# A change to a kernel

A Trainium2 kernel in raw Bass. Each change is traced through the code before it is run; then its result is given, and at the end why.

## The inputs

From the reference program:

~~~python
kernel_name = 'mk_cond_resid_d4_seqx_r8_8c8696'
~~~

The reference program's inputs, by name, type and shape:

~~~text
x: float32 [8, 256, 128]
cond_8: float32 [8, 8]
L0_cond_weight: float32 [8, 128, 128]
L0_cond_mask: float32 [128, 128]
L0_cond_bias: float32 [128]
L1_cond_W_base: float32 [128, 128]
L1_cond_b_base: float32 [128]
L1_cond_As: float32 [8, 16, 128]
L1_cond_Bs: float32 [8, 128, 16]
L2_cond_skill_gate: float32 [8, 128, 512]
L2_cond_skill_up: float32 [8, 128, 512]
L2_cond_skill_down: float32 [8, 512, 128]
L2_cond_shared_gate: float32 [128, 512]
L2_cond_shared_up: float32 [128, 512]
L2_cond_shared_down: float32 [512, 128]
L3_cond_W_up: float32 [8, 256, 128]
L3_cond_b_up: float32 [8, 256]
L3_cond_W_gate: float32 [8, 256, 128]
L3_cond_b_gate: float32 [8, 256]
L3_cond_W_down: float32 [8, 128, 256]
L3_cond_b_down: float32 [8, 128]
~~~

## The kernel

This version passes the check below. Parts that the changes do not touch are left out, as marked.

~~~python
from contextlib import ExitStack
import numpy as np
import concourse.bass as bass
from concourse import mybir
F32 = mybir.dt.float32
F32R = mybir.dt.float32r
I32 = mybir.dt.int32
ALU = mybir.AluOpType
ACT = mybir.ActivationFunctionType
AX_X = mybir.AxisListType.X
P = 128
B, S, D = 8, 256, 128
E = 8
RANK = 16
LORA_SCALE = 32.0 / RANK
I_MOE = 512
H_L3 = 256
TOKENS = B * S
PAIR = 2 * S
PAIRS = B // 2
SLAB = 3 * 256
SLAB_GU = 512
HALVES = I_MOE // 256
SLABS_EXPERTS = E * HALVES
SLABS_L3 = E
SHARED_AT = (SLABS_EXPERTS + SLABS_L3) * SLAB
SLABS = SLABS_EXPERTS + SLABS_L3 + HALVES
MOE_LAYER_SCALE = 1.0 / 12
TBLK = D // RANK
UNITS_SHARED = PAIRS * 4
UNITS_ROUTED = B * 4
PREPS = UNITS_ROUTED + B
R0 = UNITS_SHARED
T0 = UNITS_SHARED + UNITS_ROUTED
W_SLOTS = 4
H_SLOTS = 4
DOWN_LAG = 3
ACC_AT = 2
ACC_BIAS = 2
WARM_UP = 4
GU_DVE = 256
GU_DVE_L3 = 128
DVE_ROUNDS = 2
POOL_SUMS = range(2, 4)
OUT_GROUPS = ((0, 1), (1, 2), (2, 3), (4, 5), (3, 4), (5, 6), (6, 7), (7, 8))
DMA = 16
C_BLOCK = 0
C_DELTA = C_BLOCK + E
C_RANK = C_DELTA + RANK
C_IDENT = C_RANK + E
C_COLS = C_IDENT + P
def build(nc, xT, cond, consts, w_l0, lin, vecs, l0_bias, slabs, outT):
    with ExitStack() as ctx:
        def sb(name, shape, dt=F32):
            return ctx.enter_context(nc.sbuf_tensor(name, shape, dt))
        def bank(name):
            return ctx.enter_context(nc.psum_tensor(name, [P, 512], F32))
        def sem(name):
            return ctx.enter_context(nc.semaphore(name))
        w_all = sb("w_all", [P, SLABS * SLAB])
        x_in = sb("x_in", [P, TOKENS])
        cond_sb = sb("cond_sb", [P, B, E])
        const_sb = sb("const_sb", [P, C_COLS])
        w_l0_sb = sb("w_l0_sb", [P, TBLK, P])
        lin_sb = sb("lin_sb", [P, 4, P])
        bias_row = sb("bias_row", [P, P])
        vec_sb = sb("vec_sb", [P, 2 + 5 * E])
        block_of = const_sb[:, C_BLOCK:C_BLOCK + E]
        delta = const_sb[:, C_DELTA:C_DELTA + RANK]
        rank_e = const_sb[:, C_RANK:C_RANK + E]
        ident = const_sb[:, C_IDENT:C_IDENT + P]
        mask, lora_a, lora_bT, w_baseT = (lin_sb[:, k, :] for k in range(4))
        bias_l0, bias_l1 = vec_sb[:, 0:1], vec_sb[:, 1:2]
        bias_l3 = vec_sb[:, 2:].rearrange("p (k e) -> p k e", e=E)
        cond_blk = sb("cond_blk", [P, B, E])
        cond_row = sb("cond_row", [P, B])
        cond_scaled = sb("cond_scaled", [P, B])
        y_diag = sb("y_diag", [P, B, RANK])
        lora_bw = sb("lora_bw", [P, B, P])
        base_i = sb("base_i", [P, P])
        a_bias_prod = sb("a_bias_prod", [P, P])
        a_bias = sb("a_bias", [P, 1])
        a_bias_y = sb("a_bias_y", [P, B])
# ... lines 84 to 86 left out
        c_b = sb("c_b", [P, B])
        x_res = sb("x_res", [P, TOKENS])
        x_hi = sb("x_hi", [P, TOKENS], F32R)
        x_lo = sb("x_lo", [P, TOKENS], F32R)
        top1 = sb("top1", [P, B])
        shifted = sb("shifted", [P, B, E])
# ... lines 93 to 95 left out
        hit = sb("hit", [P, 2, B, E])
        key = sb("key", [P, B, E])
        first = sb("first", [P, 2, B])
        one_hot = sb("one_hot", [P, 2, B, E])
        rest = sb("rest", [P, B, E])
# ... lines 101 to 110 left out
        sh_hi = sb("sh_hi", [P, HALVES * SLAB], F32R)
        sh_lo = sb("sh_lo", [P, HALVES * SLAB], F32R)
# ... lines 113 to 122 left out
        acc_ps = ctx.enter_context(nc.psum_tensor("acc", [P, 2 * 512], F32))
        spare = [bank("spare0"), bank("spare1")]
        last_gate = [gate_ps[1][:, 0:S], gate_ps[0][:, 0:S]]
        last_up = [up_ps[1][:, 0:S], spare[1][:, 0:S]]
        m_banks = [gate_ps[0], up_ps[0], gate_ps[1], up_ps[1]]
        d_small, d_vecs, d_bias_row, d_lin, d_w_l0, d_w_l0b, d_x, d_experts, d_l3 = (
            sem(n) for n in ("d_small", "d_vecs", "d_bias_row", "d_lin", "d_w_l0", "d_w_l0b", "d_x", "d_experts", "d_l3"))
        d_shared = [sem("d_shared0"), sem("d_shared1")]
        d_out = sem("d_out")
        dve_step, zeros_ready = sem("dve_step"), sem("zeros_ready")
        scaled_ready, bias_prod_ready = sem("scaled_ready"), sem("bias_prod_ready")
        y_ready, bw_ready, bw_ready2 = sem("y_ready"), sem("bw_ready"), sem("bw_ready2")
        w0_sum, lora_sum = sem("w0_sum"), sem("lora_sum")
        w0_ready, r1_ready = sem("w0_ready"), sem("r1_ready")
        m_sum, m_ready = sem("m_sum"), sem("m_ready")
        a_bias_ready, c_sum = sem("a_bias_ready"), sem("c_sum")
        x2_sum, x2_ready, x2_second_ready, x2_hi, x2_lo_first, x2_lo = (
            sem(n) for n in ("x2_sum", "x2_ready", "x2_second_ready", "x2_hi", "x2_lo_first", "x2_lo"))
        shift_ready, exp_ready, table_ready = sem("shift_ready"), sem("exp_ready"), sem("table_ready")
        sh_hi_ready, sh_lo_ready = sem("sh_hi_ready"), sem("sh_lo_ready")
        gate_ready, up_ready = sem("gate_ready"), sem("up_ready")
# ... lines 144 to 146 left out
        acc_read = sem("acc_read")
# ... lines 148 to 152 left out
        def acc(group, n):
            return acc_ps[:, bass.ds((group % 2) * 512, n)]
        def l3_acc(t):
            return (acc(0, S), acc(1, S), spare[0][:, 0:S])[t % 3]
        def slab_of(engine, q):
            return engine.value_load(slab_at[0:1, bass.ds(q, 1)], min_val=0, max_val=SHARED_AT - SLAB)
        def x2_ps(b):
            if b < 2:
                return spare[b][:, 0:S]
            return (acc_ps[:, 512:1024], spare[0], spare[1])[b // 2 - 1][:, (b % 2) * S:(b % 2 + 1) * S]
        def rows(ap, b):
            return ap.unsqueeze(1).to_broadcast([P, b, ap.shape[-1]])
        @block.sync
        def _(sp):
            sp.dma_start(cond_sb[:, :, :], cond.unsqueeze(0).to_broadcast([P, B, E])).then_inc(d_small, DMA)
            sp.dma_start(const_sb[:, :], consts).then_inc(d_small, DMA)
            sp.dma_start(w_l0_sb[:, 0:4, :], w_l0[:, 0:4, :]).then_inc(d_w_l0, DMA)
            sp.dma_start(lin_sb[:, :, :], lin).then_inc(d_lin, DMA)
            sp.dma_start(w_l0_sb[:, 4:8, :], w_l0[:, 4:8, :]).then_inc(d_w_l0b, DMA)
            sp.dma_start(bias_row[:, :], l0_bias.unsqueeze(0).to_broadcast([P, P])).then_inc(d_bias_row, DMA)
            sp.dma_start(vec_sb[:, :], vecs).then_inc(d_vecs, DMA)
            sp.dma_start(x_in[:, :], xT).then_inc(d_x, DMA)
            for k, arrived in enumerate(d_shared):
                at = slice(SHARED_AT + k * SLAB, SHARED_AT + (k + 1) * SLAB)
                sp.dma_start(w_all[:, at], slabs[:, at]).then_inc(arrived, DMA)
            for e in range(E):
                at = slice(e * HALVES * SLAB, (e + 1) * HALVES * SLAB)
                sp.dma_start(w_all[:, at], slabs[:, at]).then_inc(d_experts, DMA)
            for e in range(0, E, 2):
                at = slice((SLABS_EXPERTS + e) * SLAB, (SLABS_EXPERTS + e + 2) * SLAB)
                sp.dma_start(w_all[:, at], slabs[:, at]).then_inc(d_l3, DMA)
            for first_b, after_b in OUT_GROUPS:
                last_b = after_b - 1
                if last_b in POOL_SUMS:
                    sp.wait_ge(summed, last_b - POOL_SUMS[0] + 1)
                else:
                    sp.wait_ge(acc_read, ACC_BIAS + PAIRS + B + last_b + 1)
                at = slice(first_b * S, after_b * S)
                sp.dma_start(outT[:, at], x_in[:, at]).then_inc(d_out, DMA)
            sp.wait_ge(d_out, len(OUT_GROUPS) * DMA)
        @block.tensor
        def _(pe):
            def mm(out, lhsT, rhs, start, stop):
                return nc.tensor.matmul(out, lhsT, rhs, start=start, stop=stop)
            def split_product(out, a_hi, a_lo, b_hi, b_lo, start=True, stop=True):
                mm(out, a_hi, b_hi, start, False)
                mm(out, a_hi, b_lo, False, False)
                return mm(out, a_lo, b_hi, False, stop)
            pe.wait_ge(zeros_ready, 1)
            for _ in range(WARM_UP):
                mm(acc_ps[:, 0:S], zeros[:, 0:P], zeros[:], True, True)
            pe.wait_ge(y_ready, 1)
            for k in range(2):
                pe.wait_ge((d_w_l0, d_w_l0b)[k], DMA)
                for i in range(4):
                    last = mm(spare[k][:, i * P:(i + 1) * P], w_l0_sb[:, 4 * k + i, :],
                              y_diag[:].rearrange("p b t -> p (b t)"), True, True)
                last.then_inc(w0_sum, 1)
                pe.wait_ge((bw_ready, bw_ready2)[k], 1)
                mm(gate_ps[k][:], lora_a, lora_bw[:, 4 * k:4 * k + 4, :].rearrange("p b o -> p (b o)"),
                   True, True).then_inc(lora_sum, 1)
            pe.wait_ge(d_vecs, DMA)
            pe.wait_ge(a_bias_ready, 1)
            mm(acc_ps[:, 0:B], base_i[:], bias_l0.to_broadcast([P, B]), True, False)
            mm(acc_ps[:, 0:B], lora_bT, a_bias_y[:], False, True).then_inc(c_sum, 1)
            def matrix(p):
                pe.wait_ge(r1_ready, p // 2 + 1)
                pe.wait_ge(w0_ready, 2)
                for b in (2 * p, 2 * p + 1):
                    at = (b % 2) * P
                    last = mm(m_banks[p][:, at:at + P], w0_b[:, b, :], r1_b[:, b, :], True, True)
                last.then_inc(m_sum, 1)
            for p in range(3):
                matrix(p)
            pe.wait_ge(d_x, DMA)
            def x2(p):
                pe.wait_ge(m_ready, p + 1)
                if p == 2:
                    pe.wait_ge(x2_ready, 1)
                if p == 3:
                    pe.wait_ge(x2_second_ready, 1)
                for k in range(2):
                    b = 2 * p + k
                    last = mm(x2_ps(b), m_b[:, b, :],
                              x_in[:, b * S:(b + 1) * S], True, True)
                last.then_inc(x2_sum, 1)
            def banks_free(u, first_use):
                if not first_use:
                    pe.wait_ge(act_done, u - 1 if not isinstance(u, int) or u <= T0 + 1 else T0 + 2 * (u - 1 - T0))
                    pe.wait_ge(prod_done, u - 1)
            def shared_up(p, c, first_use=False):
                u = 4 * p + c
                banks_free(u, first_use)
                at = (c // 2) * SLAB + (c % 2) * P
                tok = bass.ds(p * PAIR, PAIR)
                for out, off, done in ((gate_ps[c % 2], 0, gate_ready), (up_ps[c % 2], 256, up_ready)):
                    w = slice(at + off, at + off + P)
                    split_product(out[:], sh_hi[:, w], sh_lo[:, w], x_hi[:, tok], x_lo[:, tok]).then_inc(done, 1)
            def first_shared_up():
                pe.wait_ge(x2_hi, 1)
                parts = ((gate_ps[0], slice(0, P), gate_ready), (up_ps[0], slice(256, 256 + P), up_ready))
                for out, w, _ in parts:
                    mm(out[:], sh_hi[:, w], x_hi[:, 0:PAIR], True, False)
                    mm(out[:], sh_lo[:, w], x_hi[:, 0:PAIR], False, False)
                pe.wait_ge(x2_lo_first, 1)
                for out, w, done in parts:
                    mm(out[:], sh_hi[:, w], x_lo[:, 0:PAIR], False, True).then_inc(done, 1)
            def hidden_split(u):
                pe.wait_ge(h_hi_done, u + 1)
                pe.wait_ge(h_lo_done, u + 1)
            def acc_bank_free(group):
                pe.wait_ge(acc_read, group + 1)
            def shared_down(p, c):
                u = 4 * p + c
# ... lines 267 to 285 left out
            def slab_down(u, q, slot, out, start, stop):
                hidden_split(u)
                pe.wait_ge(wd_hi_done, q + 1)
                pe.wait_ge(wd_lo_done, q + 1)
                for c in range(2):
                    w = slice(SLAB_GU + c * P, SLAB_GU + (c + 1) * P)
                    h = slice(c * S, (c + 1) * S)
                    last = split_product(out, w_hi[:, slot, w], w_lo[:, slot, w],
                                         h_hi[:, slot, h], h_lo[:, slot, h],
                                         start and c == 0, stop and c == 1)
                last.then_inc(down_done, 1)
            def routed_down(b, j):
                if j == 0:
                    acc_bank_free(PAIRS + b)
                slab_down(R0 + 4 * b + j, 4 * b + j, j, acc(b, S), j == 0, j == 3)
            x2(0)
            matrix(3)
            x2(1)
            for c in range(4):
                pe.wait_ge(sh_hi_ready, c // 2 + 1)
                pe.wait_ge(sh_lo_ready, c // 2 + 1)
                if c < 2:
                    pe.wait_ge(m_ready, 2 * (c + 1))
                if c == 0:
# ... lines 310 to 316 left out
            with pe.Fori(1, PAIRS) as p:
                pe.wait_ge(x2_hi, p + 1)
                pe.wait_ge(x2_lo, p)
                for c in range(4):
# ... lines 321 to 353 left out
            def last_down():
                t = B - 1
                pe.wait_ge(acc_read, ACC_BIAS + PAIRS + B + t - 2)
                pe.wait_ge(wd_hi_done, PREPS)
                pe.wait_ge(wd_lo_done, PREPS)
                for c in range(2):
                    pe.wait_ge(h_hi_done, T0 + t + 1 + c)
                    pe.wait_ge(h_lo_done, T0 + t + 1 + c)
                    w = slice(SLAB_GU + c * P, SLAB_GU + (c + 1) * P)
                    h = slice(c * S, (c + 1) * S)
                    last = split_product(l3_acc(t), w_hi[:, t % 4, w], w_lo[:, t % 4, w],
                                         h_hi[:, t % 4, h], h_lo[:, t % 4, h], c == 0, c == 1)
                last.then_inc(down_done, 1)
# ... lines 367 to 379 left out
            last_down()
        @block.scalar
        def _(act):
            act.wait_ge(shift_ready, 1)
            nc.scalar.activation(expd[:], shifted[:], ACT.Exp).then_inc(exp_ready, 1)
            nc.scalar.activation(table_first[:, 0:1], cond_sb[:, 0, 0:1], ACT.Gelu_apprx_tanh)
            def round_shared(k):
                act.wait_ge(d_shared[k], DMA)
                at = slice(k * SLAB, (k + 1) * SLAB)
                nc.scalar.activation(sh_hi[:, at], w_all[:, SHARED_AT + k * SLAB:SHARED_AT + (k + 1) * SLAB],
                                     ACT.Copy).then_inc(sh_hi_ready, 1)
            def x2(p):
                act.wait_ge(x2_sum, p + 1)
                act.wait_ge(acc_read, ACC_BIAS)
                for b in (2 * p, 2 * p + 1) if p else (0,):
                    last = nc.scalar.activation(x_res[:, b * S:(b + 1) * S], x2_ps(b),
                                                ACT.Identity, bias=c_b[:, b:b + 1])
                last.then_inc(x2_ready, 1)
                act.wait_ge(x2_ready, p + 1)
                if p == 0:
                    act.wait_ge(x2_second_ready, 1)
                at = slice(p * PAIR, (p + 1) * PAIR)
                nc.scalar.activation(x_hi[:, at], x_res[:, at], ACT.Copy).then_inc(x2_hi, 1)
            round_shared(0)
            x2(0)
            round_shared(1)
            x2(1)
            def gelu(u, k):
                act.wait_ge(gate_ready, u + 1)
                if not (isinstance(u, int) and u < 2):
                    act.wait_ge(prod_done, u - 1)
                nc.scalar.activation(h_act[:, k, :], gate_ps[k][:], ACT.Gelu_apprx_tanh).then_inc(act_done, 1)
            def round_h(u, slot):
                act.wait_ge(prod_done, u + 1)
                if not (isinstance(u, int) and u < H_SLOTS):
                    act.wait_ge(down_done, u + 1 - H_SLOTS)
                nc.scalar.activation(h_hi[:, slot, :], h_full[:, slot, :], ACT.Copy).then_inc(h_hi_done, 1)
            def round_gate_up(q):
# ... lines 418 to 463 left out
            def add_bias(t):
                act.wait_ge(down_done, T0 + t + 1)
                act.wait_ge(acc_read, ACC_BIAS + PAIRS + B + t)
                nc.scalar.activation(x_in[:, t * S:(t + 1) * S], l3_acc(t), ACT.Identity,
                                     bias=bias_b[:, 4, t:t + 1]).then_inc(acc_read, 1)
# ... lines 469 to 495 left out
            add_bias(3)
            act.wait_ge(down_done, u + 1 - H_SLOTS)
            for c in range(2):
                act.wait_ge(prod_done, u + 1 + c)
                h = slice(c * S, (c + 1) * S)
                nc.scalar.activation(h_hi[:, t % 4, h], h_full[:, t % 4, h], ACT.Copy).then_inc(h_hi_done, 1)
        @block.gpsimd
        def _(pool):
            pool.wait_ge(scaled_ready, 1)
            pool.wait_ge(d_lin, DMA)
            nc.gpsimd.tensor_tensor(lora_bw[:, 4:8], rows(lora_bT, 4),
                                    cond_scaled[:, 4:8].unsqueeze(2).to_broadcast([P, 4, P]),
                                    ALU.mult).then_inc(bw_ready2, 1)
            for k in range(HALVES):
                pool.wait_ge(d_shared[k], DMA)
                at = slice(k * SLAB, (k + 1) * SLAB)
                pool.wait_ge(sh_hi_ready, k + 1)
                nc.gpsimd.tensor_tensor(sh_lo[:, at], w_all[:, SHARED_AT + k * SLAB:SHARED_AT + (k + 1) * SLAB],
                                        sh_hi[:, at].bitcast(F32), ALU.subtract).then_inc(sh_lo_ready, 1)
            for p in range(1, PAIRS):
                pool.wait_ge(x2_hi, p + 1)
                at = slice(p * PAIR, (p + 1) * PAIR)
                nc.gpsimd.tensor_tensor(x_lo[:, at], x_res[:, at], x_hi[:, at].bitcast(F32),
                                        ALU.subtract).then_inc(x2_lo, 1)
            pool.wait_ge(table_ready, 1)
            pool.wait_ge(d_vecs, DMA)
# ... lines 522 to 524 left out
            def lo_down(q, slot):
                at = pool.value_load(slab_at[0:1, bass.ds(q, 1)], min_val=0, max_val=SHARED_AT - SLAB)
                pool.wait_ge(wd_hi_done, q + 1)
                nc.gpsimd.tensor_tensor(w_lo[:, slot, SLAB_GU:], w_all[:, bass.ds(at + SLAB_GU, SLAB - SLAB_GU)],
                                        w_hi[:, slot, SLAB_GU:].bitcast(F32), ALU.subtract).then_inc(wd_lo_done, 1)
# ... lines 530 to 556 left out
            def add_residual(t):
                pool.wait_ge(acc_read, ACC_BIAS + PAIRS + B + t + 1)
                at = slice(t * S, (t + 1) * S)
                nc.gpsimd.tensor_tensor(x_in[:, at], x_in[:, at], x_res[:, at], ALU.add).then_inc(summed, 1)
# ... lines 561 to 570 left out
        def _(dve):
            V = nc.vector
            steps = [0]
            def then(ins):
                steps[0] += 1
                ins.then_inc(dve_step, 1)
                dve.wait_ge(dve_step, steps[0])
            def over_e(ap):
                return ap.unsqueeze(2).to_broadcast([P, B, E])
            def choose():
                then(V.tensor_tensor(hit[:, 0], cond_sb[:], over_e(top1[:]), ALU.is_equal))
                then(V.tensor_tensor(key[:], hit[:, 0], rows(rank_e, B), ALU.mult))
                then(V.tensor_reduce(first[:, 0], key[:], AX_X, ALU.max))
                then(V.tensor_tensor(one_hot[:, 0], rows(rank_e, B), over_e(first[:, 0]), ALU.is_equal))
            def choose_second():
                then(V.scalar_tensor_tensor(rest[:], one_hot[:, 0], -3.0e38, cond_sb[:], ALU.mult, ALU.add))
                then(V.tensor_reduce(top2[:], rest[:], AX_X, ALU.max))
                then(V.tensor_tensor(hit[:, 1], rest[:], over_e(top2[:]), ALU.is_equal))
                then(V.tensor_tensor(key[:], hit[:, 1], rows(rank_e, B), ALU.mult))
                then(V.tensor_reduce(first[:, 1], key[:], AX_X, ALU.max))
                then(V.tensor_tensor(one_hot[:, 1], rows(rank_e, B), over_e(first[:, 1]), ALU.is_equal))
            def weigh():
                dve.wait_ge(exp_ready, 1)
                then(V.tensor_reduce(exp_sum[:], expd[:], AX_X, ALU.add))
                then(V.reciprocal(exp_sum[:], exp_sum[:]))
                then(V.tensor_tensor(probs[:], expd[:], over_e(exp_sum[:]), ALU.mult))
                then(V.tensor_tensor(picked[:].rearrange("p k b e -> p k (b e)"),
                                     one_hot[:].rearrange("p k b e -> p k (b e)"),
                                     rows(probs[:].rearrange("p b e -> p (b e)"), 2), ALU.mult))
                then(V.tensor_reduce(w_pick[:], picked[:], AX_X, ALU.add))
            def normalise():
# ... lines 602 to 605 left out
                then(V.scalar_tensor_tensor(w_route[:].rearrange("p (b k) -> p k b", k=2), w_norm[:],
                                            MOE_LAYER_SCALE, w_part[:], ALU.mult, ALU.add))
            def tabulate():
                table = slab_at[0:1, 0:UNITS_ROUTED].rearrange("p (b k h) -> p k b h", k=2, h=HALVES)
                for k in range(2):
                    for h in range(HALVES):
                        V.tensor_scalar(table[:, k, :, h], first[0:1, k], -float(HALVES * SLAB),
                                        float((E * HALVES + h) * SLAB), ALU.mult, ALU.add)
                V.tensor_scalar(slab_at[0:1, UNITS_ROUTED:], first[0:1, 0], -float(SLAB),
                                float((SLABS_EXPERTS + E) * SLAB), ALU.mult, ALU.add).then_inc(table_ready, 1)
            def choose_biases():
                then(V.tensor_reduce(bias_b[:], bias_prod[:], AX_X, ALU.add))
            V.memset(zeros[:], 0.0).then_inc(zeros_ready, 1)
            dve.wait_ge(d_small, 2 * DMA)
            then(V.tensor_tensor(cond_blk[:], cond_sb[:], rows(block_of, B), ALU.mult))
            then(V.tensor_reduce(cond_row[:], cond_blk[:], AX_X, ALU.add))
            V.tensor_tensor(y_diag[:], cond_row[:].unsqueeze(2).to_broadcast([P, B, RANK]),
                            rows(delta, B), ALU.mult).then_inc(y_ready, 1)
            V.tensor_scalar(cond_scaled[:], cond_row[:], LORA_SCALE, None, ALU.mult).then_inc(scaled_ready, 1)
            then(V.tensor_reduce(top1[:], cond_sb[:], AX_X, ALU.max))
            V.tensor_tensor(shifted[:], cond_sb[:], over_e(top1[:]), ALU.subtract).then_inc(shift_ready, 1)
            choose()
            dve.wait_ge(d_lin, DMA)
            dve.wait_ge(scaled_ready, 1)
            V.tensor_tensor(lora_bw[:, 0:4], rows(lora_bT, 4),
                            cond_scaled[:, 0:4].unsqueeze(2).to_broadcast([P, 4, P]),
                            ALU.mult).then_inc(bw_ready, 1)
            V.tensor_tensor(base_i[:], ident, w_baseT, ALU.add)
            dve.wait_ge(d_bias_row, DMA)
            then(V.tensor_tensor(a_bias_prod[:], lora_a, bias_row[:], ALU.mult))
            then(V.tensor_reduce(a_bias[:], a_bias_prod[:], AX_X, ALU.add))
            V.tensor_scalar(a_bias_y[:], cond_scaled[:], a_bias[:], None, ALU.mult).then_inc(a_bias_ready, 1)
            for k in range(2):
                dve.wait_ge(w0_sum, k + 1)
                kk = slice(4 * k, 4 * k + 4)
                V.tensor_tensor(
                    w0_b[:].rearrange("o b (k t) -> o k b t", t=RANK)[:, kk],
                    spare[k][:].rearrange("o (k b t) -> o k b t", k=4, t=RANK),
                    mask.rearrange("o (k t) -> o k t", t=RANK)[:, kk].unsqueeze(2).to_broadcast([P, 4, B, RANK]),
                    ALU.mult).then_inc(w0_ready, 1)
                dve.wait_ge(lora_sum, k + 1)
                V.tensor_tensor(r1_b[:, 4 * k:4 * k + 4, :], gate_ps[k][:].rearrange("c (b o) -> c b o", b=4),
                                rows(base_i[:], 4), ALU.add).then_inc(r1_ready, 1)
            dve.wait_ge(r1_ready, 2)
            dve.wait_ge(d_vecs, DMA)
            dve.wait_ge(c_sum, 1)
            V.tensor_scalar(c_b[:], acc_ps[:, 0:B], bias_l1, None, ALU.add).then_inc(acc_read, ACC_BIAS)
            for k in range(PAIRS):
                dve.wait_ge(m_sum, k + 1)
                bb = slice(2 * k, 2 * k + 2)
                V.tensor_tensor(m_b[:, bb, :],
                                m_banks[k][:, 0:2 * P].rearrange("c (b o) -> c b o", b=2),
                                r1_b[:, bb, :], ALU.add).then_inc(m_ready, 1)
                if k == 1:
                    dve.wait_ge(x2_sum, 1)
                    V.tensor_scalar(x_res[:, S:2 * S], x2_ps(1), c_b[:, 1:2], None,
                                    ALU.add).then_inc(x2_second_ready, 1)
                if k == 2:
                    dve.wait_ge(x2_hi, 1)
                    V.tensor_tensor(x_lo[:, 0:PAIR], x_res[:, 0:PAIR], x_hi[:, 0:PAIR].bitcast(F32),
                                    ALU.subtract).then_inc(x2_lo_first, 1)
            choose_second()
            tabulate()
            def lo_h(u, slot):
                dve.wait_ge(h_hi_done, u + 1)
                V.tensor_tensor(h_lo[:, slot, :], h_full[:, slot, :], h_hi[:, slot, :].bitcast(F32),
                                ALU.subtract).then_inc(h_lo_done, 1)
            def full_slot_free(u):
                if not (isinstance(u, int) and u < H_SLOTS):
                    dve.wait_ge(h_lo_done, u + 1 - H_SLOTS)
            def product(u, slot, weight=None):
                k = slot % 2
                full_slot_free(u)
                dve.wait_ge(act_done, u + 1)
                dve.wait_ge(up_ready, u + 1)
                if weight is None:
                    ins = V.tensor_tensor(h_full[:, slot, :], h_act[:, k, :], up_ps[k][:], ALU.mult)
                else:
                    ins = V.scalar_tensor_tensor(h_full[:, slot, :], h_act[:, k, :], weight, up_ps[k][:],
                                                 ALU.mult, ALU.mult)
                ins.then_inc(prod_done, 1)
# ... lines 687 to 691 left out
            def round_x3(b):
                dve.wait_ge(acc_read, ACC_BIAS + PAIRS + b + 1)
                at = bass.ds(b * S, S)
                V.tensor_copy(x_hi[:, at], x_res[:, at]).then_inc(x3_hi, 1)
            def lo_gate_up(q, slot, at=None, split=GU_DVE):
                if at is None:
                    at = slab_of(dve, q)
                dve.wait_ge(gu_hi_done, q + 1)
                V.tensor_tensor(w_lo[:, slot, 0:split], w_all[:, bass.ds(at, split)],
                                w_hi[:, slot, 0:split].bitcast(F32), ALU.subtract).then_inc(gu_lo_done, 1)
            product(0, 0)
            weigh()
            for c in range(1, 4):
                product(c, c)
                lo_h(c - 1, c - 1)
            def shared_pair(p, last):
                for c in range(4):
                    u = 4 * p + c
                    product(u, c)
                    lo_h(u - 1, (c - 1) % 4)
                    if last and c == 0:
                        normalise()
                    if last and c == 3:
                        dve.wait_ge(bias_prod_ready, 5)
                        choose_biases()
                    if c == ACC_AT:
                        add_acc(p - 1, PAIR, 4 * p)
                    if last and c >= 1:
                        lo_gate_up(c - 1, c - 1)
# ... lines 721 to 748 left out
            def l3_slab(q):
                if q not in l3_at:
                    l3_at[q] = slab_of(dve, q)
                return l3_at[q]
            def finish(t):
                dve.wait_ge(down_done, T0 + t + 1)
                at = slice(t * S, (t + 1) * S)
                V.scalar_tensor_tensor(x_in[:, at], l3_acc(t), bias_b[:, 4, t:t + 1], x_res[:, at],
                                       ALU.add, ALU.add).then_inc(acc_read, 1)
# ... lines 758 to 787 left out
            for c in range(2):
# ... lines 789 to 793 left out
                if c == 0:
                    lo_h(u - 1, (u - 1) % 4)
            dve.wait_ge(acc_read, ACC_BIAS + PAIRS + B + 4)
            finish(4)
            for c in range(2):
                dve.wait_ge(h_hi_done, u + 1 + c)
                h = slice(c * S, (c + 1) * S)
                V.tensor_tensor(h_lo[:, t % 4, h], h_full[:, t % 4, h], h_hi[:, t % 4, h].bitcast(F32),
                                ALU.subtract).then_inc(h_lo_done, 1)
            for t in range(5, B):
                finish(t)
def constants():
    p = np.arange(P)
    c = np.zeros((P, C_COLS), np.float32)
    c[:, C_BLOCK:C_BLOCK + E] = p[:, None] // RANK == np.arange(E)
    c[:, C_DELTA:C_DELTA + RANK] = p[:, None] % RANK == np.arange(RANK)
    c[:, C_RANK:C_RANK + E] = E - np.arange(E)
    c[:, C_IDENT:] = np.eye(P)
    return c
def kernel(x, cond_8, L0_cond_weight, L0_cond_mask, L0_cond_bias, L1_cond_W_base, L1_cond_b_base,
           L1_cond_As, L1_cond_Bs, L2_cond_skill_gate, L2_cond_skill_up, L2_cond_skill_down,
           L2_cond_shared_gate, L2_cond_shared_up, L2_cond_shared_down, L3_cond_W_up, L3_cond_b_up,
           L3_cond_W_gate, L3_cond_b_gate, L3_cond_W_down, L3_cond_b_down):
    import concourse.bacc as bacc
    from concourse.bass_utils import run_bass_kernel_spmd
    a = np.asarray
    cat = np.concatenate
    def moe_slabs(gate, up, down):
        n = gate.shape[0]
        cols = [w.reshape(n, D, HALVES, 256).transpose(1, 0, 2, 3) for w in (gate, up)]
        rows = down.reshape(n, HALVES, 2, P, D).transpose(3, 0, 1, 2, 4).reshape(P, n, HALVES, 2 * D)
        return cat([*cols, rows], axis=3).reshape(P, n * HALVES * SLAB)
    up3, gate3 = (a(w).transpose(2, 0, 1) for w in (L3_cond_W_up, L3_cond_W_gate))
    down3 = a(L3_cond_W_down).transpose(2, 0, 1).reshape(2, P, E, D).transpose(1, 2, 0, 3).reshape(P, E, 2 * D)
    slabs = cat([
        moe_slabs(a(L2_cond_skill_gate), a(L2_cond_skill_up), a(L2_cond_skill_down)),
        cat([up3, gate3, down3], axis=2).reshape(P, E * SLAB),
        moe_slabs(a(L2_cond_shared_gate)[None], a(L2_cond_shared_up)[None], a(L2_cond_shared_down)[None]),
    ], axis=1)
    w_l0 = a(L0_cond_weight).reshape(E, D, TBLK, RANK).transpose(0, 3, 2, 1).reshape(P, TBLK, D)
    lin = np.stack([a(L0_cond_mask), a(L1_cond_As).reshape(P, D),
                    a(L1_cond_Bs).transpose(0, 2, 1).reshape(P, D), a(L1_cond_W_base).T], axis=1)
    chunks = [a(v).reshape(E, 2, P).transpose(2, 1, 0).reshape(P, 2 * E) for v in (L3_cond_b_up, L3_cond_b_gate)]
    vecs = cat([a(L0_cond_bias)[:, None], a(L1_cond_b_base)[:, None], *chunks, a(L3_cond_b_down).T], axis=1)
    data = {
        "xT": a(x).transpose(2, 0, 1).reshape(P, TOKENS), "cond": a(cond_8), "consts": constants(),
        "w_l0": w_l0, "lin": lin, "vecs": vecs, "l0_bias": a(L0_cond_bias), "slabs": slabs,
    }
    data = {k: np.ascontiguousarray(v) for k, v in data.items()}
    nc = bacc.Bacc("TRN2", target_bir_lowering=False, num_devices=1)
    args = {k: nc.dram_tensor(k, v.shape, F32, kind="ExternalInput").ap() for k, v in data.items()}
    outT = nc.dram_tensor("outT", (P, TOKENS), F32, kind="ExternalOutput").ap()
    build(nc, outT=outT, **args)
    r = run_bass_kernel_spmd(nc, [data], core_ids=[0])
    got = r.results[0]["outT"]
    return np.ascontiguousarray(got.reshape(P, B, S).transpose(1, 2, 0))
~~~

## The check

Each version is built for the chip and then run in the instruction-level simulator with its race detector on. The run must end, and the outputs must be finite and agree with the reference within bounds. A version can fail by a data race, a semaphore race, a deadlock, NaN or inf, wrong values, a read of memory that it has not written, or a refusal by the build. The simulator fills memory that was never written with NaN and refuses most reads of bytes that still belong to an earlier tile.

## Change 1, to the kernel above

~~~diff
--- before.py
+++ after.py
@@ -44,12 +44,12 @@
 POOL_SUMS = range(2, 4)
 OUT_GROUPS = ((0, 1), (1, 2), (2, 3), (4, 5), (3, 4), (5, 6), (6, 7), (7, 8))
 DMA = 16
-C_BLOCK = 0
-C_DELTA = C_BLOCK + E
-C_RANK = C_DELTA + RANK
-C_IDENT = C_RANK + E
-C_COLS = C_IDENT + P
-def build(nc, xT, cond, consts, w_l0, lin, vecs, l0_bias, slabs, outT):
+C_COND = 0
+C_ROW = C_COND + B * E
+C_DIAG = C_ROW + B
+C_RANK = C_DIAG + B * RANK
+C_COLS = C_RANK + E
+def build(nc, xT, cond, w_l0, lin, vecs, l0_bias, slabs, outT):
     with ExitStack() as ctx:
         def sb(name, shape, dt=F32):
             return ctx.enter_context(nc.sbuf_tensor(name, shape, dt))
@@ -59,23 +59,19 @@
             return ctx.enter_context(nc.semaphore(name))
         w_all = sb("w_all", [P, SLABS * SLAB])
         x_in = sb("x_in", [P, TOKENS])
-        cond_sb = sb("cond_sb", [P, B, E])
-        const_sb = sb("const_sb", [P, C_COLS])
+        cond_all = sb("cond_all", [P, C_COLS])
         w_l0_sb = sb("w_l0_sb", [P, TBLK, P])
-        lin_sb = sb("lin_sb", [P, 4, P])
+        lin_sb = sb("lin_sb", [P, 5, P])
         bias_row = sb("bias_row", [P, P])
         vec_sb = sb("vec_sb", [P, 2 + 5 * E])
-        block_of = const_sb[:, C_BLOCK:C_BLOCK + E]
-        delta = const_sb[:, C_DELTA:C_DELTA + RANK]
-        rank_e = const_sb[:, C_RANK:C_RANK + E]
-        ident = const_sb[:, C_IDENT:C_IDENT + P]
-        mask, lora_a, lora_bT, w_baseT = (lin_sb[:, k, :] for k in range(4))
+        cond_sb = cond_all[:, C_COND:C_ROW].rearrange("p (b e) -> p b e", e=E)
+        cond_row = cond_all[:, C_ROW:C_DIAG]
+        y_diag = cond_all[:, C_DIAG:C_RANK]
+        rank_e = cond_all[:, C_RANK:C_COLS]
+        mask, lora_a, lora_bT, w_baseT, ident = (lin_sb[:, k, :] for k in range(5))
         bias_l0, bias_l1 = vec_sb[:, 0:1], vec_sb[:, 1:2]
         bias_l3 = vec_sb[:, 2:].rearrange("p (k e) -> p k e", e=E)
-        cond_blk = sb("cond_blk", [P, B, E])
-        cond_row = sb("cond_row", [P, B])
         cond_scaled = sb("cond_scaled", [P, B])
-        y_diag = sb("y_diag", [P, B, RANK])
         lora_bw = sb("lora_bw", [P, B, P])
         base_i = sb("base_i", [P, P])
         a_bias_prod = sb("a_bias_prod", [P, P])
@@ -125,19 +121,20 @@
         last_gate = [gate_ps[1][:, 0:S], gate_ps[0][:, 0:S]]
         last_up = [up_ps[1][:, 0:S], spare[1][:, 0:S]]
         m_banks = [gate_ps[0], up_ps[0], gate_ps[1], up_ps[1]]
-        d_small, d_vecs, d_bias_row, d_lin, d_w_l0, d_w_l0b, d_x, d_experts, d_l3 = (
-            sem(n) for n in ("d_small", "d_vecs", "d_bias_row", "d_lin", "d_w_l0", "d_w_l0b", "d_x", "d_experts", "d_l3"))
+        d_cond, d_vecs, d_bias_row, d_lin, d_w_l0, d_w_l0b, d_x, d_experts, d_l3 = (
+            sem(n) for n in ("d_cond", "d_vecs", "d_bias_row", "d_lin", "d_w_l0", "d_w_l0b", "d_x", "d_experts", "d_l3"))
         d_shared = [sem("d_shared0"), sem("d_shared1")]
         d_out = sem("d_out")
         dve_step, zeros_ready = sem("dve_step"), sem("zeros_ready")
         scaled_ready, bias_prod_ready = sem("scaled_ready"), sem("bias_prod_ready")
-        y_ready, bw_ready, bw_ready2 = sem("y_ready"), sem("bw_ready"), sem("bw_ready2")
+        bw_ready, bw_ready2, base_ready = sem("bw_ready"), sem("bw_ready2"), sem("base_ready")
+        pool_step = sem("pool_step")
         w0_sum, lora_sum = sem("w0_sum"), sem("lora_sum")
         w0_ready, r1_ready = sem("w0_ready"), sem("r1_ready")
         m_sum, m_ready = sem("m_sum"), sem("m_ready")
         a_bias_ready, c_sum = sem("a_bias_ready"), sem("c_sum")
-        x2_sum, x2_ready, x2_second_ready, x2_hi, x2_lo_first, x2_lo = (
-            sem(n) for n in ("x2_sum", "x2_ready", "x2_second_ready", "x2_hi", "x2_lo_first", "x2_lo"))
+        x2_sum, x2_ready, x2_first_ready, x2_hi_half, x2_hi, x2_lo_first, x2_lo = (
+            sem(n) for n in ("x2_sum", "x2_ready", "x2_first_ready", "x2_hi_half", "x2_hi", "x2_lo_first", "x2_lo"))
         shift_ready, exp_ready, table_ready = sem("shift_ready"), sem("exp_ready"), sem("table_ready")
         sh_hi_ready, sh_lo_ready = sem("sh_hi_ready"), sem("sh_lo_ready")
         gate_ready, up_ready = sem("gate_ready"), sem("up_ready")
@@ -164,13 +161,8 @@
             return ap.unsqueeze(1).to_broadcast([P, b, ap.shape[-1]])
         @block.sync
         def _(sp):
-            sp.dma_start(cond_sb[:, :, :], cond.unsqueeze(0).to_broadcast([P, B, E])).then_inc(d_small, DMA)
-            sp.dma_start(const_sb[:, :], consts).then_inc(d_small, DMA)
             sp.dma_start(w_l0_sb[:, 0:4, :], w_l0[:, 0:4, :]).then_inc(d_w_l0, DMA)
-            sp.dma_start(lin_sb[:, :, :], lin).then_inc(d_lin, DMA)
             sp.dma_start(w_l0_sb[:, 4:8, :], w_l0[:, 4:8, :]).then_inc(d_w_l0b, DMA)
-            sp.dma_start(bias_row[:, :], l0_bias.unsqueeze(0).to_broadcast([P, P])).then_inc(d_bias_row, DMA)
-            sp.dma_start(vec_sb[:, :], vecs).then_inc(d_vecs, DMA)
             sp.dma_start(x_in[:, :], xT).then_inc(d_x, DMA)
             for k, arrived in enumerate(d_shared):
                 at = slice(SHARED_AT + k * SLAB, SHARED_AT + (k + 1) * SLAB)
@@ -201,20 +193,17 @@
             pe.wait_ge(zeros_ready, 1)
             for _ in range(WARM_UP):
                 mm(acc_ps[:, 0:S], zeros[:, 0:P], zeros[:], True, True)
-            pe.wait_ge(y_ready, 1)
+            pe.wait_ge(d_cond, DMA)
             for k in range(2):
                 pe.wait_ge((d_w_l0, d_w_l0b)[k], DMA)
                 for i in range(4):
                     last = mm(spare[k][:, i * P:(i + 1) * P], w_l0_sb[:, 4 * k + i, :],
-                              y_diag[:].rearrange("p b t -> p (b t)"), True, True)
+                              y_diag, True, True)
                 last.then_inc(w0_sum, 1)
+            for k in range(2):
                 pe.wait_ge((bw_ready, bw_ready2)[k], 1)
                 mm(gate_ps[k][:], lora_a, lora_bw[:, 4 * k:4 * k + 4, :].rearrange("p b o -> p (b o)"),
                    True, True).then_inc(lora_sum, 1)
-            pe.wait_ge(d_vecs, DMA)
-            pe.wait_ge(a_bias_ready, 1)
-            mm(acc_ps[:, 0:B], base_i[:], bias_l0.to_broadcast([P, B]), True, False)
-            mm(acc_ps[:, 0:B], lora_bT, a_bias_y[:], False, True).then_inc(c_sum, 1)
             def matrix(p):
                 pe.wait_ge(r1_ready, p // 2 + 1)
                 pe.wait_ge(w0_ready, 2)
@@ -222,15 +211,19 @@
                     at = (b % 2) * P
                     last = mm(m_banks[p][:, at:at + P], w0_b[:, b, :], r1_b[:, b, :], True, True)
                 last.then_inc(m_sum, 1)
-            for p in range(3):
-                matrix(p)
+            matrix(0)
+            matrix(1)
+            pe.wait_ge(d_vecs, DMA)
+            pe.wait_ge(base_ready, 1)
+            pe.wait_ge(a_bias_ready, 1)
+            mm(acc_ps[:, 0:B], base_i[:], bias_l0.to_broadcast([P, B]), True, False)
+            mm(acc_ps[:, 0:B], lora_bT, a_bias_y[:], False, True).then_inc(c_sum, 1)
             pe.wait_ge(d_x, DMA)
             def x2(p):
                 pe.wait_ge(m_ready, p + 1)
-                if p == 2:
-                    pe.wait_ge(x2_ready, 1)
-                if p == 3:
-                    pe.wait_ge(x2_second_ready, 1)
+                if p >= 2:
+                    pe.wait_ge(x2_first_ready, 2)
+                    pe.wait_ge(x2_hi, 1)
                 for k in range(2):
                     b = 2 * p + k
                     last = mm(x2_ps(b), m_b[:, b, :],
@@ -253,10 +246,12 @@
                 parts = ((gate_ps[0], slice(0, P), gate_ready), (up_ps[0], slice(256, 256 + P), up_ready))
                 for out, w, _ in parts:
                     mm(out[:], sh_hi[:, w], x_hi[:, 0:PAIR], True, False)
-                    mm(out[:], sh_lo[:, w], x_hi[:, 0:PAIR], False, False)
                 pe.wait_ge(x2_lo_first, 1)
+                for out, w, _ in parts:
+                    mm(out[:], sh_hi[:, w], x_lo[:, 0:PAIR], False, False)
+                pe.wait_ge(sh_lo_ready, 1)
                 for out, w, done in parts:
-                    mm(out[:], sh_hi[:, w], x_lo[:, 0:PAIR], False, True).then_inc(done, 1)
+                    mm(out[:], sh_lo[:, w], x_hi[:, 0:PAIR], False, True).then_inc(done, 1)
             def hidden_split(u):
                 pe.wait_ge(h_hi_done, u + 1)
                 pe.wait_ge(h_lo_done, u + 1)
@@ -299,11 +294,13 @@
                     acc_bank_free(PAIRS + b)
                 slab_down(R0 + 4 * b + j, 4 * b + j, j, acc(b, S), j == 0, j == 3)
             x2(0)
+            matrix(2)
             matrix(3)
             x2(1)
             for c in range(4):
                 pe.wait_ge(sh_hi_ready, c // 2 + 1)
-                pe.wait_ge(sh_lo_ready, c // 2 + 1)
+                if c > 0:
+                    pe.wait_ge(sh_lo_ready, c // 2 + 1)
                 if c < 2:
                     pe.wait_ge(m_ready, 2 * (c + 1))
                 if c == 0:
@@ -380,8 +377,17 @@
             last_down()
         @block.scalar
         def _(act):
+            act.dma_start(cond_all[:, :], cond).then_inc(d_cond, DMA)
+            act.dma_start(lin_sb[:, :, :], lin).then_inc(d_lin, DMA)
+            act.dma_start(bias_row[:, :], l0_bias.unsqueeze(0).to_broadcast([P, P])).then_inc(d_bias_row, DMA)
+            act.dma_start(vec_sb[:, :], vecs).then_inc(d_vecs, DMA)
             act.wait_ge(shift_ready, 1)
             nc.scalar.activation(expd[:], shifted[:], ACT.Exp).then_inc(exp_ready, 1)
+            act.wait_ge(d_lin, DMA)
+            act.wait_ge(scaled_ready, 1)
+            for b in range(4, B):
+                last = nc.scalar.activation(lora_bw[:, b], lora_bT, ACT.Identity, scale=cond_scaled[:, b:b + 1])
+            last.then_inc(bw_ready2, 1)
             nc.scalar.activation(table_first[:, 0:1], cond_sb[:, 0, 0:1], ACT.Gelu_apprx_tanh)
             def round_shared(k):
                 act.wait_ge(d_shared[k], DMA)
@@ -391,17 +397,21 @@
             def x2(p):
                 act.wait_ge(x2_sum, p + 1)
                 act.wait_ge(acc_read, ACC_BIAS)
-                for b in (2 * p, 2 * p + 1) if p else (0,):
+                for b in (2 * p, 2 * p + 1):
                     last = nc.scalar.activation(x_res[:, b * S:(b + 1) * S], x2_ps(b),
                                                 ACT.Identity, bias=c_b[:, b:b + 1])
                 last.then_inc(x2_ready, 1)
-                act.wait_ge(x2_ready, p + 1)
-                if p == 0:
-                    act.wait_ge(x2_second_ready, 1)
+                act.wait_ge(x2_ready, p)
                 at = slice(p * PAIR, (p + 1) * PAIR)
                 nc.scalar.activation(x_hi[:, at], x_res[:, at], ACT.Copy).then_inc(x2_hi, 1)
+            def first_x2():
+                act.wait_ge(x2_sum, 1)
+                act.wait_ge(acc_read, ACC_BIAS)
+                nc.scalar.activation(x_hi[:, 0:S], x2_ps(0), ACT.Identity, bias=c_b[:, 0:1]).then_inc(x2_hi_half, 1)
+                act.wait_ge(x2_first_ready, 1)
+                nc.scalar.activation(x_hi[:, S:2 * S], x2_ps(1), ACT.Identity, bias=c_b[:, 1:2]).then_inc(x2_hi, 1)
             round_shared(0)
-            x2(0)
+            first_x2()
             round_shared(1)
             x2(1)
             def gelu(u, k):
@@ -501,11 +511,10 @@
                 nc.scalar.activation(h_hi[:, t % 4, h], h_full[:, t % 4, h], ACT.Copy).then_inc(h_hi_done, 1)
         @block.gpsimd
         def _(pool):
-            pool.wait_ge(scaled_ready, 1)
             pool.wait_ge(d_lin, DMA)
-            nc.gpsimd.tensor_tensor(lora_bw[:, 4:8], rows(lora_bT, 4),
-                                    cond_scaled[:, 4:8].unsqueeze(2).to_broadcast([P, 4, P]),
-                                    ALU.mult).then_inc(bw_ready2, 1)
+            nc.gpsimd.tensor_tensor(base_i[:], ident, w_baseT, ALU.add).then_inc(base_ready, 1)
+            pool.wait_ge(d_bias_row, DMA)
+            nc.gpsimd.tensor_tensor(a_bias_prod[:], lora_a, bias_row[:], ALU.mult).then_inc(pool_step, 1)
             for k in range(HALVES):
                 pool.wait_ge(d_shared[k], DMA)
                 at = slice(k * SLAB, (k + 1) * SLAB)
@@ -578,12 +587,12 @@
             def over_e(ap):
                 return ap.unsqueeze(2).to_broadcast([P, B, E])
             def choose():
-                then(V.tensor_tensor(hit[:, 0], cond_sb[:], over_e(top1[:]), ALU.is_equal))
+                then(V.tensor_tensor(hit[:, 0], cond_sb, over_e(top1[:]), ALU.is_equal))
                 then(V.tensor_tensor(key[:], hit[:, 0], rows(rank_e, B), ALU.mult))
                 then(V.tensor_reduce(first[:, 0], key[:], AX_X, ALU.max))
                 then(V.tensor_tensor(one_hot[:, 0], rows(rank_e, B), over_e(first[:, 0]), ALU.is_equal))
             def choose_second():
-                then(V.scalar_tensor_tensor(rest[:], one_hot[:, 0], -3.0e38, cond_sb[:], ALU.mult, ALU.add))
+                then(V.scalar_tensor_tensor(rest[:], one_hot[:, 0], -3.0e38, cond_sb, ALU.mult, ALU.add))
                 then(V.tensor_reduce(top2[:], rest[:], AX_X, ALU.max))
                 then(V.tensor_tensor(hit[:, 1], rest[:], over_e(top2[:]), ALU.is_equal))
                 then(V.tensor_tensor(key[:], hit[:, 1], rows(rank_e, B), ALU.mult))
@@ -616,25 +625,15 @@
             def choose_biases():
                 then(V.tensor_reduce(bias_b[:], bias_prod[:], AX_X, ALU.add))
             V.memset(zeros[:], 0.0).then_inc(zeros_ready, 1)
-            dve.wait_ge(d_small, 2 * DMA)
-            then(V.tensor_tensor(cond_blk[:], cond_sb[:], rows(block_of, B), ALU.mult))
-            then(V.tensor_reduce(cond_row[:], cond_blk[:], AX_X, ALU.add))
-            V.tensor_tensor(y_diag[:], cond_row[:].unsqueeze(2).to_broadcast([P, B, RANK]),
-                            rows(delta, B), ALU.mult).then_inc(y_ready, 1)
-            V.tensor_scalar(cond_scaled[:], cond_row[:], LORA_SCALE, None, ALU.mult).then_inc(scaled_ready, 1)
-            then(V.tensor_reduce(top1[:], cond_sb[:], AX_X, ALU.max))
-            V.tensor_tensor(shifted[:], cond_sb[:], over_e(top1[:]), ALU.subtract).then_inc(shift_ready, 1)
-            choose()
+            dve.wait_ge(d_cond, DMA)
+            V.tensor_scalar(cond_scaled[:], cond_row, LORA_SCALE, None, ALU.mult).then_inc(scaled_ready, 1)
+            then(V.tensor_reduce(top1[:], cond_sb, AX_X, ALU.max))
+            V.tensor_tensor(shifted[:], cond_sb, over_e(top1[:]), ALU.subtract).then_inc(shift_ready, 1)
             dve.wait_ge(d_lin, DMA)
             dve.wait_ge(scaled_ready, 1)
             V.tensor_tensor(lora_bw[:, 0:4], rows(lora_bT, 4),
                             cond_scaled[:, 0:4].unsqueeze(2).to_broadcast([P, 4, P]),
                             ALU.mult).then_inc(bw_ready, 1)
-            V.tensor_tensor(base_i[:], ident, w_baseT, ALU.add)
-            dve.wait_ge(d_bias_row, DMA)
-            then(V.tensor_tensor(a_bias_prod[:], lora_a, bias_row[:], ALU.mult))
-            then(V.tensor_reduce(a_bias[:], a_bias_prod[:], AX_X, ALU.add))
-            V.tensor_scalar(a_bias_y[:], cond_scaled[:], a_bias[:], None, ALU.mult).then_inc(a_bias_ready, 1)
             for k in range(2):
                 dve.wait_ge(w0_sum, k + 1)
                 kk = slice(4 * k, 4 * k + 4)
@@ -643,29 +642,39 @@
                     spare[k][:].rearrange("o (k b t) -> o k b t", k=4, t=RANK),
                     mask.rearrange("o (k t) -> o k t", t=RANK)[:, kk].unsqueeze(2).to_broadcast([P, 4, B, RANK]),
                     ALU.mult).then_inc(w0_ready, 1)
+            dve.wait_ge(pool_step, 1)
+            then(V.tensor_reduce(a_bias[:], a_bias_prod[:], AX_X, ALU.add))
+            V.tensor_scalar(a_bias_y[:], cond_scaled[:], a_bias[:], None, ALU.mult).then_inc(a_bias_ready, 1)
+            dve.wait_ge(base_ready, 1)
+            for k in range(2):
                 dve.wait_ge(lora_sum, k + 1)
                 V.tensor_tensor(r1_b[:, 4 * k:4 * k + 4, :], gate_ps[k][:].rearrange("c (b o) -> c b o", b=4),
                                 rows(base_i[:], 4), ALU.add).then_inc(r1_ready, 1)
             dve.wait_ge(r1_ready, 2)
-            dve.wait_ge(d_vecs, DMA)
-            dve.wait_ge(c_sum, 1)
-            V.tensor_scalar(c_b[:], acc_ps[:, 0:B], bias_l1, None, ALU.add).then_inc(acc_read, ACC_BIAS)
-            for k in range(PAIRS):
+            def combine(k):
                 dve.wait_ge(m_sum, k + 1)
                 bb = slice(2 * k, 2 * k + 2)
                 V.tensor_tensor(m_b[:, bb, :],
                                 m_banks[k][:, 0:2 * P].rearrange("c (b o) -> c b o", b=2),
                                 r1_b[:, bb, :], ALU.add).then_inc(m_ready, 1)
-                if k == 1:
-                    dve.wait_ge(x2_sum, 1)
-                    V.tensor_scalar(x_res[:, S:2 * S], x2_ps(1), c_b[:, 1:2], None,
-                                    ALU.add).then_inc(x2_second_ready, 1)
-                if k == 2:
-                    dve.wait_ge(x2_hi, 1)
-                    V.tensor_tensor(x_lo[:, 0:PAIR], x_res[:, 0:PAIR], x_hi[:, 0:PAIR].bitcast(F32),
-                                    ALU.subtract).then_inc(x2_lo_first, 1)
-            choose_second()
-            tabulate()
+            combine(0)
+            combine(1)
+            dve.wait_ge(d_vecs, DMA)
+            dve.wait_ge(c_sum, 1)
+            V.tensor_scalar(c_b[:], acc_ps[:, 0:B], bias_l1, None, ALU.add).then_inc(acc_read, ACC_BIAS)
+            dve.wait_ge(acc_read, ACC_BIAS)
+            dve.wait_ge(x2_sum, 1)
+            for b in (1, 0):
+                if b == 0:
+                    dve.wait_ge(x2_hi_half, 1)
+                V.tensor_scalar(x_res[:, b * S:(b + 1) * S], x2_ps(b), c_b[:, b:b + 1], None,
+                                ALU.add).then_inc(x2_first_ready, 1)
+            combine(2)
+            dve.wait_ge(x2_hi, 1)
+            dve.wait_ge(x2_first_ready, 2)
+            V.tensor_tensor(x_lo[:, 0:PAIR], x_res[:, 0:PAIR], x_hi[:, 0:PAIR].bitcast(F32),
+                            ALU.subtract).then_inc(x2_lo_first, 1)
+            combine(3)
             def lo_h(u, slot):
                 dve.wait_ge(h_hi_done, u + 1)
                 V.tensor_tensor(h_lo[:, slot, :], h_full[:, slot, :], h_hi[:, slot, :].bitcast(F32),
@@ -700,10 +709,16 @@
                 V.tensor_tensor(w_lo[:, slot, 0:split], w_all[:, bass.ds(at, split)],
                                 w_hi[:, slot, 0:split].bitcast(F32), ALU.subtract).then_inc(gu_lo_done, 1)
             product(0, 0)
-            weigh()
+            choose()
             for c in range(1, 4):
                 product(c, c)
                 lo_h(c - 1, c - 1)
+                if c == 1:
+                    choose_second()
+                if c == 2:
+                    tabulate()
+                if c == 3:
+                    weigh()
             def shared_pair(p, last):
                 for c in range(4):
                     u = 4 * p + c
@@ -802,13 +817,15 @@
                                 ALU.subtract).then_inc(h_lo_done, 1)
             for t in range(5, B):
                 finish(t)
-def constants():
+def cond_layout(cond):
     p = np.arange(P)
     c = np.zeros((P, C_COLS), np.float32)
-    c[:, C_BLOCK:C_BLOCK + E] = p[:, None] // RANK == np.arange(E)
-    c[:, C_DELTA:C_DELTA + RANK] = p[:, None] % RANK == np.arange(RANK)
-    c[:, C_RANK:C_RANK + E] = E - np.arange(E)
-    c[:, C_IDENT:] = np.eye(P)
+    c[:, C_COND:C_ROW] = cond.reshape(1, B * E)
+    c[:, C_ROW:C_DIAG] = cond.T[p // RANK]
+    diag = c[:, C_DIAG:C_RANK].reshape(P, B, RANK)
+    diag[p, :, p % RANK] = cond.T[p // RANK]
+    c[:, C_DIAG:C_RANK] = diag.reshape(P, B * RANK)
+    c[:, C_RANK:] = E - np.arange(E)
     return c
 def kernel(x, cond_8, L0_cond_weight, L0_cond_mask, L0_cond_bias, L1_cond_W_base, L1_cond_b_base,
            L1_cond_As, L1_cond_Bs, L2_cond_skill_gate, L2_cond_skill_up, L2_cond_skill_down,
@@ -832,11 +849,12 @@
     ], axis=1)
     w_l0 = a(L0_cond_weight).reshape(E, D, TBLK, RANK).transpose(0, 3, 2, 1).reshape(P, TBLK, D)
     lin = np.stack([a(L0_cond_mask), a(L1_cond_As).reshape(P, D),
-                    a(L1_cond_Bs).transpose(0, 2, 1).reshape(P, D), a(L1_cond_W_base).T], axis=1)
+                    a(L1_cond_Bs).transpose(0, 2, 1).reshape(P, D), a(L1_cond_W_base).T,
+                    np.eye(P, dtype=np.float32)], axis=1)
     chunks = [a(v).reshape(E, 2, P).transpose(2, 1, 0).reshape(P, 2 * E) for v in (L3_cond_b_up, L3_cond_b_gate)]
     vecs = cat([a(L0_cond_bias)[:, None], a(L1_cond_b_base)[:, None], *chunks, a(L3_cond_b_down).T], axis=1)
     data = {
-        "xT": a(x).transpose(2, 0, 1).reshape(P, TOKENS), "cond": a(cond_8), "consts": constants(),
+        "xT": a(x).transpose(2, 0, 1).reshape(P, TOKENS), "cond": cond_layout(a(cond_8)),
         "w_l0": w_l0, "lin": lin, "vecs": vecs, "l0_bias": a(L0_cond_bias), "slabs": slabs,
     }
     data = {k: np.ascontiguousarray(v) for k, v in data.items()}
~~~

### Trace

1. Hunks in order.
- Constants: `cond_all` columns are cond 0:64, row 64:72, diag 72:200, rank 200:208; `ident` becomes `lin_sb[:, 4]`.
- Semaphores: `d_cond`, `base_ready`, `pool_step`, `x2_first_ready`, `x2_hi_half` added; `d_small`, `y_ready`, `x2_second_ready` removed.
- Sync: the cond, const, lin, bias_row and vecs loads are removed.
- PE: waits on `d_cond`; the `spare[k]` and `gate_ps[k]` loops are split; the `c_sum` group follows `matrix(1)`; `x2(p>=2)` waits change; `first_shared_up` is reordered; `matrix(2)` follows `x2(0)`; the `sh_lo_ready` wait is skipped at c=0.
- ACT: four DMAs, `lora_bw[:, 4:8]`, `first_x2`, `x2_ready` count `p`.
- Pool: `base_i`, `a_bias_prod`.
- DVE: prologue reordered, `combine`, `x_res[0:2S]`, routing calls moved.
- Host: `cond_layout`, identity stacked into `lin`.

2. Host values. The old `cond_row[p,b]` is the sum over e of `cond[b,e]*(p//16==e)`, which is `cond.T[p // RANK]`. `diag[p, :, p % RANK]` has shape (128,8) and fills b-major, t-minor, the old `"p (b t)"` order. The write-back covers a reshape that copies. `y_diag` is [128,128], as the matmul into `spare[k][:, i*P:(i+1)*P]` needs.

3. Loads on the ACT queue. These are plain fp32 copies with one semaphore each, waited at 16. Is every reader behind its load?
- `y_diag`: `pe.wait_ge(d_cond, DMA)`.
- ACT's `cond_sb` read follows `shift_ready`, raised by DVE after `d_cond`.
- PE's `lora_a` read follows `bw_ready`, raised after `dve.wait_ge(d_lin, DMA)`.
- `mask` is behind that same DVE wait; Pool waits `d_lin` and `d_bias_row`.
- Pool's unprinted lines lost `scaled_ready` but still sit behind `table_ready`.

4. New producers. ACT writes `lora_bw[:, b]`, b=4..7, with the [128,1] scale `cond_scaled[:, b:b+1]` after `scaled_ready`; the Trainium skill, "ScalarE: Activation LUTs", allows a per-partition pointer scale. Only the last of four increments `bw_ready2`; ScalarE's queue is strict FIFO and the slices are disjoint from DVE's 0:4. Identity is among the cheap functions, so no set problem arises. `base_i` is read by DVE after `dve.wait_ge(base_ready, 1)` and by PE after `pe.wait_ge(base_ready, 1)`. `a_bias_prod` is read after `dve.wait_ge(pool_step, 1)`. Pool operands are all SBUF. `cond_scaled` is read on DVE after `dve.wait_ge(scaled_ready, 1)`.

5. Bank reuse by `matrix(p)`.
- p=0 overwrites `gate_ps[0]`, read by `r1_b` k=0: `r1_ready >= 1`.
- p=1 writes `up_ps[0]` and reads `r1_b[2:4]`: `r1_ready >= 1`.
- p=2 overwrites `gate_ps[1]`: `r1_ready >= 2`; p=3 likewise.
- `x2(0)` overwrites `spare[0]`, `spare[1]`, last read by the `w0_b` products; `pe.wait_ge(w0_ready, 2)` precedes it.
- The `c_sum` group in `acc_ps[:, 0:B]` keeps start True then False as adjacent matmuls, after the warm-ups in PE order.

6. `spare[0]` and `spare[1]` now each have two readers, ACT and DVE. The Trainium skill, "PSUM — Partial Sum Buffer", says two engines on one bank and quadrant collide, reads included. Can they overlap?
- `spare[0]`: ACT reads it and raises `x2_hi_half`; DVE reads b=0 only after `dve.wait_ge(x2_hi_half, 1)`.
- `spare[1]`: DVE reads b=1 first, raising `x2_first_ready` to 1; ACT reads it after `act.wait_ge(x2_first_ready, 1)`. Only DVE increments, in FIFO order, so 1 means b=1.
- Concurrent pairs are always on different banks.
- Both readers follow `x2_sum >= 1`, and `c_b` through `acc_read >= 2`, which DVE now waits on itself.
- `x2(2)` rewrites `spare[0]`, `x2(3)` `spare[1]`: `x2_first_ready >= 2` covers both DVE reads; `x2_hi >= 1` is ACT's read of `spare[1]`, and its read of `spare[0]` precedes DVE's b=0 through `x2_hi_half`. Where PE calls `x2(2)` and `x2(3)` is left out.

7. ACT counts. `x2(0)` is no longer called, so `x2(1)` brings `x2_ready` to 1 and waits 1; p=2 waits 2, p=3 waits 3. `x2_hi` runs 1 (`first_x2`), 2, 3, 4, matching `x2_hi >= p + 1` on PE and Pool. `x2_hi >= 1` is attached to the second half; the first half is the earlier instruction of the same FIFO engine, and DVE also has `x2_hi_half`.

8. `x_hi[:, 0:PAIR]` now comes straight from PSUM into an F32R tile with Identity plus bias, where it was a Copy from `x_res`. Source PSUM, destination SBUF, and a pointer bias are legal for ScalarE. Whether the builder restricts an F32R output to Copy, the Trainium skill does not say. Values: `x_lo = x_res - x_hi` is taken after `x2_hi >= 1` and `x2_first_ready >= 2`, so hi plus lo rebuilds `x_res` whichever way hi rounds.

9. `first_shared_up`. Each bank gets start on `sh_hi·x_hi`, then `sh_hi·x_lo` after `x2_lo_first`, then `sh_lo·x_hi` after the new `pe.wait_ge(sh_lo_ready, 1)`, replacing the wait skipped at c=0. The two groups are in separate banks. `m_ready >= 2` frees `gate_ps[0]` and `up_ps[0]`; c=1 waits `m_ready >= 4`.

10. Cycle search.
- PE: `matrix(0,1)`, `c_sum` (needs `a_bias_ready`, raised before the `r1` loop), `x2(0)` (`m_ready` 1), `matrix(2,3)`, `x2(1)` (`m_ready` 2), `first_shared_up`.
- DVE: `combine(0,1)`, `c_sum`, `x2_sum` 1, b=1, b=0, `combine(2)` (`m_sum` 3), `x_lo`, `combine(3)`, `product(0,0)`.
- ACT: `round_shared(0)` needs only its DMA, then `first_x2`.
- Pool: `sh_lo` 0 needs only `sh_hi_ready` 1.
Each wait has a producer that does not depend on it; `bw_ready2` needs only `shift_ready`, `d_lin`, `scaled_ready`.

11. Moved routing. The order `choose`, `choose_second`, `tabulate`, `weigh`, `normalise` keeps each input written first, through `then`. `table_ready` now needs `product(2)` and `lo_h(1)`. Does anything those need wait on the table? Pool's wait follows `x2_lo` for p=1..3, and units 0 to 2 use `x2_lo_first` and `sh_lo`. `expd` is guarded by `exp_ready` inside `weigh`. DVE's `slab_of` in the last shared pair comes many waited steps after `tabulate`. ACT's and DVE's waits on `table_ready`, `round_gate_up`, `shared_down`, `add_acc` and `normalise` are left out.

12. Weighing. No printed line shows a race, a cycle or a wrong value. The riskiest new access is the shared reading of `spare[0]` and `spare[1]`, closed by `dve.wait_ge(x2_hi_half, 1)` and `act.wait_ge(x2_first_ready, 1)`. Remaining risks, in order: a build refusal of the F32R Identity output, the later `table_ready` against unseen waits, and an increment the detector finds unordered with a wait. The forecast is a pass.

Verdict before the run: it passes the check (chance of passing: 72 in 100).

### Result

The version passed the check. It also gave the right result on a Trainium2 chip.

## Why change 1 passed

A near version failed with a data race:

~~~text
PsumBankConflict: PSUM bank conflict (core 0): Activation READ(spare0) and the earlier DVE READ(spare0) both use PSUM bank 6, partitions 0-31, and nothing orders them: the earlier instruction is DVE instruction #15 and engine Activation is only synchronized with DVE instructions through #14.
[cut]
~~~

From that version to this one:

~~~diff
--- before.py
+++ after.py
@@ -134,6 +134,6 @@
         m_sum, m_ready = sem("m_sum"), sem("m_ready")
         a_bias_ready, c_sum = sem("a_bias_ready"), sem("c_sum")
-        x2_sum, x2_ready, x2_first_ready, x2_hi, x2_lo_first, x2_lo = (
-            sem(n) for n in ("x2_sum", "x2_ready", "x2_first_ready", "x2_hi", "x2_lo_first", "x2_lo"))
+        x2_sum, x2_ready, x2_first_ready, x2_hi_half, x2_hi, x2_lo_first, x2_lo = (
+            sem(n) for n in ("x2_sum", "x2_ready", "x2_first_ready", "x2_hi_half", "x2_hi", "x2_lo_first", "x2_lo"))
         shift_ready, exp_ready, table_ready = sem("shift_ready"), sem("exp_ready"), sem("table_ready")
         sh_hi_ready, sh_lo_ready = sem("sh_hi_ready"), sem("sh_lo_ready")
@@ -223,5 +223,5 @@
                 pe.wait_ge(m_ready, p + 1)
                 if p >= 2:
-                    pe.wait_ge(x2_first_ready, p - 1)
+                    pe.wait_ge(x2_first_ready, 2)
                     pe.wait_ge(x2_hi, 1)
                 for k in range(2):
@@ -408,8 +408,7 @@
                 act.wait_ge(x2_sum, 1)
                 act.wait_ge(acc_read, ACC_BIAS)
-                for b in range(2):
-                    last = nc.scalar.activation(x_hi[:, b * S:(b + 1) * S], x2_ps(b),
-                                                ACT.Identity, bias=c_b[:, b:b + 1])
-                last.then_inc(x2_hi, 1)
+                nc.scalar.activation(x_hi[:, 0:S], x2_ps(0), ACT.Identity, bias=c_b[:, 0:1]).then_inc(x2_hi_half, 1)
+                act.wait_ge(x2_first_ready, 1)
+                nc.scalar.activation(x_hi[:, S:2 * S], x2_ps(1), ACT.Identity, bias=c_b[:, 1:2]).then_inc(x2_hi, 1)
             round_shared(0)
             first_x2()
@@ -666,5 +665,7 @@
             dve.wait_ge(acc_read, ACC_BIAS)
             dve.wait_ge(x2_sum, 1)
-            for b in range(2):
+            for b in (1, 0):
+                if b == 0:
+                    dve.wait_ge(x2_hi_half, 1)
                 V.tensor_scalar(x_res[:, b * S:(b + 1) * S], x2_ps(b), c_b[:, b:b + 1], None,
                                 ALU.add).then_inc(x2_first_ready, 1)
~~~

The riskiest new access is the double reading of `spare[0]` and `spare[1]`. After `x2(0)` raises `x2_sum` to 1, ACT reads `x2_ps(0)` and `x2_ps(1)` for `x_hi`, and DVE reads the same two for `x_res`.

The deciding rule comes from the Trainium skill, "PSUM — Partial Sum Buffer": two engines on one bank and quadrant at once collide, reads against reads included, and colliding readers mostly get wrong data. The message applies the same rule.

In the near version both engines ran `for b in range(2)` behind only `x2_sum` and `acc_read`, so both began on `spare[0]`. The message names `Activation READ(spare0)` and `DVE READ(spare0)` in bank 6, partitions 0-31, unordered; these are the two b=0 reads: counted from the `memset` as #1, DVE instruction #14 is the `c_b` write that raises `acc_read`, the last one ACT waits on, and #15 is DVE's read of `x2_ps(0)`.

This version crosses the order. ACT reads `spare[0]` and raises `x2_hi_half`. DVE runs `for b in (1, 0)` and reaches b=0 only after `dve.wait_ge(x2_hi_half, 1)`. ACT reaches `spare[1]` only after `act.wait_ge(x2_first_ready, 1)`, which DVE's b=1 read raises. Reads that can overlap are on different banks.

With b=0 now second, the `spare[0]` read brings `x2_first_ready` to 2, so `pe.wait_ge(x2_first_ready, 2)` is the count that names that read before PE's overwrite in `x2(2)`; `p - 1` would give 1 there (not run). `x2(2)` also waits for `m_ready` to reach 3, which `combine(2)` raises after both DVE reads, so the runs do not show that this line was needed. In the original kernel each of these two results had one reader: ACT for b=0, DVE for b=1.

The trace in hindsight. Step 6 decided it: it found the two readers per bank and closed each with its wait, the same lines whose absence gave the near version's conflict on `spare0`.

The result settles three doubts of step 12: the builder accepts the F32R output from Identity with a bias, the later `table_ready` closes no cycle with the unseen waits, and the detector found no unordered increment.

Steps 3, 6 and 11 rested partly on left-out lines: Pool's unprinted block, the calls of `x2(2)` and `x2(3)`, and the table waits of ACT and DVE.

To carry over. When a change gives a PSUM result a second reader on another engine, list each bank's readers and find a wait between every ScalarE and VectorE pair, reads included. If the read order is swapped to stagger them, recount the semaphore value that frees each bank for the next matmul.
